# A change to a kernel

A Trainium2 kernel in raw Bass. Each change is traced through the code before it is run; then its result is given, and at the end why.

## The inputs

The reference program's inputs, by name, type and shape:

~~~text
x: float32 [6250, 256]
src: int32 [200000]
dst: int32 [200000]
L0_gnn_W: float32 [256, 256]
L0_gnn_b: float32 [256]
L0_mix_Wqkv: float32 [768, 256]
L0_mix_ln1_g: float32 [256]
L0_mix_ln1_b: float32 [256]
L0_mix_W1: float32 [256, 256]
L0_mix_b1: float32 [256]
L0_mix_W2: float32 [256, 256]
L0_mix_b2: float32 [256]
L0_mix_ln2_g: float32 [256]
L0_mix_ln2_b: float32 [256]
L0_ffn_gate_w: float32 [256, 8]
L0_ffn_gate_b: float32 [8]
L0_ffn_w1: float32 [8, 256, 1024]
L0_ffn_b1: float32 [8, 1024]
L0_ffn_w2: float32 [8, 1024, 256]
L0_ffn_b2: float32 [8, 256]
~~~

## The kernel

This version passes the check below. Parts that the changes do not touch are left out, as marked.

~~~python
from contextlib import ExitStack
import numpy as np
import concourse.bass as bass
from concourse import mybir
ALU = mybir.AluOpType
ACT = mybir.ActivationFunctionType
F32 = mybir.dt.float32
F32R = mybir.dt.float32r
BF16 = mybir.dt.bfloat16
F16 = mybir.dt.float16
I32 = mybir.dt.int32
AX = mybir.AxisListType
P = 128
N = 6250
C = 256
CH = C // P
E = 200000
NBLK = -(-N // P)
# ... lines 19 to 36 left out
NKV = -(-NBLK // KVB)
# ... lines 38 to 69 left out
def wait(eng, sem, value):
    if isinstance(value, int) and value <= 0:
        return
    eng.wait_ge(sem, value)
# ... lines 74 to 81 left out
def build(nc, x, srcR, dstR, dstF, gW, gb, WqkvT, ln1g, ln1b, W1T, b1, W2T, b2, ln2g, ln2b, gateW, gateb,
          w1, fb1, w2, fb2, out):
    feats = nc.dram_tensor("node_features", (NPAD, ROW), F32, kind="Internal").ap()
    with ExitStack() as top:
# ... lines 86 to 92 left out
        ident = sb("ident", [P, P])
# ... lines 94 to 131 left out
        w1t_sb = sb("w1t_sb", [P, CH, C])
# ... lines 133 to 135 left out
        cols = {k: sb("col_" + k, [P, CH]) for k in ("b1", "ln1g", "ln1b")}
# ... lines 137 to 145 left out
def prepare(nc, sb, ps, sem, g):
    (x, dstR, dstF, acc, res, halves, item_chunk, item_dst, place_in, item_block, ncol, rstd, nmr, dinv, headmask,
     ident, col, eps_ln, wq_sb, w1t_sb, w2t_sb, dma_w, consts, v1, sqd) = (g[k] for k in (
        "x", "dstR", "dstF", "acc", "res", "halves", "item_chunk", "item_dst", "place_in", "item_block", "ncol",
        "rstd", "nmr", "dinv", "headmask", "ident", "col", "eps_ln", "wq_sb", "w1t_sb", "w2t_sb", "dma_w",
# ... lines 151 to 166 left out
    with ExitStack() as st:
# ... lines 168 to 245 left out
        def _(sp):
# ... lines 247 to 255 left out
            sp.dma_start(w1t_sb[:], g["W1T"].rearrange("(k p) c -> p k c", p=P)).then_inc(dma_w, 16)
# ... lines 257 to 264 left out
            with nc.allow_non_contiguous_dma("small per-feature columns"):
                for k in ("b1", "ln1g", "ln1b"):
                    sp.dma_start(g["cols"][k][:], g[k].rearrange("(k p) -> p k", p=P)).then_inc(dma_w, 16)
            sp.wait_ge(dma_w, 16 * 13)
        @block.gpsimd
        def _(pool):
# ... lines 271 to 275 left out
            nc.gpsimd.memset(ident[:], 0.0).then_inc(consts, 1)
            pool.wait_ge(consts, 6)
            nc.gpsimd.affine_select(below[:], below[:], [[1, P]], ALU.is_gt, 0.0, 0, -1).then_inc(consts, 1)
            nc.gpsimd.affine_select(ident[:], ident[:], [[-1, P]], ALU.not_equal, 1.0, 0, 1).then_inc(consts, 1)
# ... lines 280 to 526 left out
        def _(s):
            s.wait_ge(consts, 8)
            nc.scalar.activation(spare[:], eps_ln[:], ACT.Sqrt)
            def root(i):
                w = slice(STD[i][0] * GR, STD[i][1] * GR)
                s.wait_ge(stat, w.stop)
                nc.scalar.activation(rstd[:, w], mv[:, w, 1], ACT.Sqrt, bias=eps_ln[:]).then_inc(std_ok, 1)
# ... lines 534 to 572 left out
        def _(t_):
# ... lines 574 to 591 left out
            def transposes(t):
# ... lines 593 to 595 left out
                for b in bs:
                    for a in range(CH):
                        mm = pe.transpose(p_tr[t % 2][:, b % 2 * CH + a, :], res[:, b, a * P:(a + 1) * P], ident[:])
# ... lines 599 to 661 left out
def edges_to_output(nc, sb, ps, sem, g):
    (srcR, dstR, acc, res, node16, item_chunk, item_dst, place_in, item_block, ncol, sqd, rstd, nmr, kvz, ident, col,
     wq_sb, w1t_sb, w2t_sb, dma_w, v1, headmask) = (g[k] for k in (
        "srcR", "dstR", "acc", "res", "halves", "item_chunk", "item_dst", "place_in", "item_block", "ncol", "sqd", "rstd",
        "nmr", "kvz", "ident", "col", "wq_sb", "w1t_sb", "w2t_sb", "dma_w", "v1", "headmask"))
# ... lines 667 to 671 left out
    first_mix = NKV
# ... lines 673 to 691 left out
    with ExitStack() as st:
# ... lines 693 to 703 left out
        x1n = work.take("x1n", [P, C])
        x1r = work.take("x1r", [P, 2, C])
        x1T = work.take("x1T", [P, CH, P])
        gT = work.take("gT", [P, CH, P])
# ... lines 708 to 737 left out
        slot_lo, slot_hi = work.take("slot_lo", [P, RGM], I32), work.take("slot_hi", [P, RGM], I32)
        low_part = work.take("low_part", [P, NS])
        node_f, gone = work.take("node_f", [P, NS]), work.take("gone", [P, NS])
        routed = Space(nc, g["mix_at"], mix_end)
        hbuf_at = -(-routed.at // 32) * 32
        xT = routed.take("xT_r", [P, XT, 2 * CH, P])
        one_hi = routed.take("one_hi_r", [P, 2, RGM, NS], BF16)
        lg, cand, cur = routed.take("lg", G8), routed.take("cand", G8), routed.take("cur", G8)
        routed.at += 2 * 2 * P * 4 - 3 * 4 * RGM * EXP
        assert NBUF * CAPE * 4 <= routed.at - hbuf_at
        hbuf = nc.alloc_sbuf_tensor_at("hbuf", [P, NBUF, CAPE], F32, offset=hbuf_at)
        rows_at = -(-routed.at // 32) * 32
        rows = routed.take("rows", [P, 2, RT, ROW])
        one_lo = nc.alloc_sbuf_tensor_at("one_lo_r", [P, 2, RGM, P], BF16, offset=rows_at)
        node_of = nc.alloc_sbuf_tensor_at("node_of", [P, 2, RGM, 2, NS], BF16, offset=rows_at + 4 * RGM * P)
        assert 4 * RGM * P + 8 * RGM * NS <= 8 * RT * ROW
        edges = Space(nc, g["halves_at"], g["halves_end"])
        w1h, w1l = edges.take("w1h", [P, CH, F], F32R), edges.take("w1l", [P, CH, F], F32R)
        w2raw = edges.take("w2raw", [P, FT, C])
        fb2_b = edges.take("fb2_b", [P, EXP, C])
        xe, yv = edges.take("xe", [P, 2, C]), edges.take("yv", [P, NBUF, C])
        lists = Space(nc, late_at, late_end)
        w1raw = lists.take("w1raw", [P, CH, F])
        bTh, bTl = lists.take("bTh", [P, CH, CAPE], F32R), lists.take("bTl", [P, CH, CAPE], F32R)
        assert 4 * CH * F <= 2 * NBLK * 2 * VI
        nodes = Space(nc, g["nodes_at"], g["nodes_end"])
        hTh, hTl = nodes.take("hTh", [P, FT, RT * P], F32R), nodes.take("hTl", [P, FT, RT * P], F32R)
        w2h, w2l = nodes.take("w2h", [P, FT, C], F32R), lists.take("w2l", [P, FT, C], F32R)
        finite = edges.take("finite", [P, NBUF, C], I32)
        kept, oo = edges.take("kept", [P, NBUF, C]), edges.take("oo", [P, 2, C])
        fbias = edges.take("fbias", [P, 2, C])
        p_b = [ps(f"p_b{i}", [P, 512], st) for i in range(2)]
        p_m = ps("p_m", [P, 512], st)
        p_s = ps("p_s", [P, 512], st)
        p_t = ps("p_t", [P, 4, P], st)
        p_q = ps("p_q", [P, 4, P], st)
        p_nd = ps("p_nd", [P, CH, 2 * P], st)
        p_y = ps("p_y", [P, 512], st)
# ... lines 776 to 782 stand in the diff
        DENSE_AT = 2
        EDGES_AT = 4
        LASTSTEP = (NV + 1) * SPV + X2_AT + 2
        e_t = [p_t, p_q]
        e_f = [*p_b, p_m, p_nd[:].rearrange("p a c -> p (a c)")]
        e_y = [p_s, p_y]
        turned_rows, p_l, p_in, p_map = p_t, p_q[:].rearrange("p a c -> p (a c)"), e_f[3], p_y
        edge_rows, coded_rows, coded, turned_codes, codes_ok = (sem(n, st) for n in (
            "edge_rows", "coded_rows", "coded", "turned_codes", "codes_ok"))
        iota_ok, one_src_ok, one_edge_ok, built, filled = (sem(n, st) for n in (
            "iota_ok", "one_src_ok", "one_edge_ok", "built", "filled"))
        dense_ok, high_moved, moved, sel_ok, combined, added, started, biased, positive_ok = (sem(n, st) for n in (
            "dense_ok", "high_moved", "moved", "sel_ok", "combined", "added", "started", "biased", "positive_ok"))
        kx_ok, kxT_ok, kr_ok, kv_act, k_ok, kvz_st = (sem("k_" + n, st) for n in ("xn", "xnT", "kr", "act", "k", "z"))
        xn_ok, xnT_ok, q_rel, q_exp, qT_ok, den_ok = (sem("m_" + n, st) for n in (
            "xn", "xnT", "qrel", "qexp", "qT", "den"))
        t_mul, t_add, s_st1, var1, roots = (sem("m_" + n, st) for n in (
            "tmul", "tadd", "st1", "var1", "roots"))
        x1n_ok, x1T_ok, gelu_ok = (sem("m_" + n, st) for n in ("x1n", "x1T", "gelu"))
        s_st2, var2, yn_ok, fin = (sem("m_" + n, st) for n in ("st2", "var2", "yn", "fin"))
        ln1b_in, bias_sum, x1_scaled, x1_row, y_sum = (sem("m_" + n, st) for n in (
            "ln1b", "biassum", "x1scaled", "x1row", "ysum"))
        (lg_ok, mean_ps, centred, x2_ok, var_ok, std, cols_ok, turned, xT_ok, l_ps, dv, bn_ok, e_ok, e_act,
         oh_ok, cum, one_lo_ok, one_hi_ok, low_node, high_node, mapped, scaled, slots_ok) = (sem("r_" + n, st) for n in (
            "lg", "mean", "centred", "x2", "var", "std", "cols", "turned", "xT", "lps", "dv", "bn", "e",
            "eact", "oh", "cum", "onelo", "onehi", "lownode", "highnode", "mapped", "scaled", "slots"))
        d_w1, d_w2 = sem("d_w1", st), sem("d_w2", st)
        sent = [sem(f"e_sent{i}", st) for i in range(2)]
        dma_x2 = sem("dma_x2", st)
        (bh_ok, bl_ok, f1_ps, r_ok, hi_ok, lo_ok, f2_ps, pb_ok, y_ok, fin_ok, sign_ok, kept_ok, sum_ok, o_ok,
         w1h_ok, w1l_ok, w2h_ok, w2l_ok) = (sem("e_" + n, st) for n in (
            "bh", "bl", "f1", "r", "hi", "lo", "f2", "pb", "y", "fin", "sign", "kept", "sum", "o", "w1h", "w1l",
            "w2h", "w2l"))
        block = st.enter_context(nc.Block())
        def step_of(q):
            return q * MIX_STEPS // NHALF
        def halves_at(step):
            return [q for q in range(step * NHALF // MIX_STEPS, min((step + 2) * NHALF // MIX_STEPS + 1, NHALF))
                    if step_of(q) == step]
        def steps_by(it, k):
            return step_of(it * PER + k) + 1
        def route_step(j):
            return max(MIX_STEPS + 8 + j * ((NV - MIX_PERIODS) * SPV) // NBLK, (j + 27) * SPV + X2_AT + 1)
        def routes_at(step):
            return [j for j in range(NBLK) if route_step(j) == step]
        def dense_range(j):
            n = SPV - DENSE_AT
            return range(max(j - DENSE_AT, 0) * NBLK // n, max(j - DENSE_AT + 1, 0) * NBLK // n)
        def kv_turned(b):
            return steps_by(b // KVB, b % KVB * KSTEP)
        def kv_made(b):
            return steps_by(b // KVB, b % KVB * KSTEP + 2)
        def kv_summed(b):
            return kv_made(b + 1)
        def x_turned(b):
            return steps_by(first_mix + b, X_AT)
# ... lines 839 to 849 stand in the diff
            return tile[:, bass.ds(b, 1), 0:C].rearrange("p a c -> p (a c)")
        def size(gi):
            return RB[gi + 1] - RB[gi]
        def blocks(gi):
            return slice(RB[gi], RB[gi + 1])
        def pairs(gi):
            return range(RB[gi] // 2, -(-RB[gi + 1] // 2))
        def blocks_of(t):
            return range(2 * t, min(2 * t + 2, NBLK))
        def nrows(t):
            return P if t < RT - 1 else LASTR
        def halves(e):
            if isinstance(e, int) and e == 0:
                return [(0, 0), (1, 0), (0, 1), (1, 1)] + [(j, h) for j in range(2, FT) for h in range(2)]
            return [(j, h) for j in range(FT) for h in range(2)]
        def both_at(e, j):
            return max(c for c, (i, h) in enumerate(halves(e)) if i == j) + 1
        def w1_piece(w, q):
            n = F * CH // PC
            return w[:, q * n // F, q * n % F:q * n % F + n]
        def w2_piece(w, q):
            return w[:, q * FT // PC:(q + 1) * FT // PC, :]
        def all_experts(eng, expert):
            for e in range(2):
                expert(e, e, True)
            with eng.Fori(1, EXP // 2 - 1) as it:
                for u in range(2):
                    expert(it * 2 + u, u, True)
            expert(EXP - 2, 0, True)
            expert(EXP - 1, 1, False)
        def wait_rows(eng, e, u, t):
            if u == 0:
                wait_apart(eng, gathered[t], e * 8 + 16, dma_fb, 32)
            else:
                rows_of_edges = 16 * (CROWS[t + 1] - CROWS[t]) if t + 1 < len(CROWS) else 0
                wait_apart(eng, arrived[t], e * 8 + 8 + rows_of_edges, dma_fb, 32)
        def load_w1(sp, e):
            sp.dma_start(w1raw[:], w1[bass.ds(e, 1)].rearrange("e (k p) f -> p (e k) f", p=P)).then_inc(d_w1, 16)
# ... lines 888 to 921 left out
                    sp.wait_ge(w2l_ok, e * PC + PC)
                    load_w2(sp, e + 1)
            all_experts(sp, expert)
        @block.gpsimd
        def _(pool):
            nc.gpsimd.iota(iota4[:], [[1, P], [0, IB]], 0, 0, allow_small_or_imprecise_dtypes=True).then_inc(iota_ok, 1)
            def edges_of(q):
                wait(pool, coded_rows, q)
                nc.gpsimd.indirect_dma_start(src_e[:], None, srcR,
                                             bass.IndirectOffsetOnAxis(item_chunk[:, q:q + 1], 0)
                                             ).then_inc(edge_rows, 16)
                nc.gpsimd.indirect_dma_start(dst_e[:], None, dstR,
                                             bass.IndirectOffsetOnAxis(item_chunk[:, q:q + 1], 0)
                                             ).then_inc(edge_rows, 16)
            def finish(c, n):
                if n == 0:
                    pool.wait_ge(yn_ok, c + 1)
                    nc.gpsimd.tensor_tensor(yn[:], yn[:], g["bias_b"]["ln2g"][:], ALU.mult).then_inc(fin, 1)
                if n == 1:
                    pool.wait_ge(fin, c * 3 + 1)
                    nc.gpsimd.tensor_tensor(yn[:], yn[:], g["bias_b"]["ln2b"][:], ALU.add).then_inc(fin, 1)
                if n == 2:
                    pool.wait_ge(fin, c * 3 + 2)
                    nc.gpsimd.tensor_tensor(dyn(res, c), dyn(res, c), yn[:], ALU.add).then_inc(fin, 1)
            def row_scaled(c):
                pool.wait_ge(x1n_ok, c + 1)
                wait(pool, y_sum, c - 1)
                nc.gpsimd.tensor_tensor(x1r[:, c % 2, :], x1n[:], g["bias_b"]["ln1g"][:], ALU.mult
                                        ).then_inc(x1_scaled, 1)
            def row_biased(c):
                pool.wait_ge(x1_scaled, c + 1)
                nc.gpsimd.tensor_tensor(x1r[:, c % 2, :], x1r[:, c % 2, :], g["bias_b"]["b2"][:], ALU.add
                                        ).then_inc(x1_row, 1)
            def step(s):
                T, j = divmod(s, SPV)
                if T % 2 == 1 and j == EDGES_AT and (T + 3) // 2 < NGRP:
                    edges_of((T + 3) // 2)
# ... lines 959 to 970 stand in the diff
            for q in range(2):
                edges_of(q)
            pool.wait_ge(bias_sum, 1)
            for n in range(LASTSTEP):
                step(n)
            def load_rows(e):
                for t in range(RT):
                    r, k = nrows(t), e * RT + t
                    nc.gpsimd.indirect_dma_start(
                        rows[0:r, e % 2, t, :], None, feats, bass.IndirectOffsetOnAxis(slot_row[0:r, k:k + 1], 0)
                        ).then_inc((gathered if e % 2 == 0 else arrived)[t], 16)
            pool.wait_ge(slots_ok, 2)
            pool.wait_ge(dma_out, 16 * NFEAT)
            load_rows(0)
            pool.wait_ge(dma_x2, 16 * NX2)
            if CAPE > CAP:
                nc.gpsimd.memset(bTh[:, :, CAP:CAPE].bitcast(F32), 0.0).then_inc(pads, 1)
                nc.gpsimd.memset(bTl[:, :, CAP:CAPE].bitcast(F32), 0.0).then_inc(pads, 1)
            nc.gpsimd.memset(hTh[:, :, CAPE:RT * P].bitcast(F32), 0.0).then_inc(pads, 1)
            nc.gpsimd.memset(hTl[:, :, CAPE:RT * P].bitcast(F32), 0.0).then_inc(pads, 1)
            load_rows(1)
            def store(e, t):
                r, k = nrows(t), e * RT + t
                pool.wait_ge(o_ok, k + 1)
                nc.gpsimd.indirect_dma_start(
                    out, bass.IndirectOffsetOnAxis(slot_node[0:r, k:k + 1], 0), oo[0:r, t % 2, :], None,
                    bounds_check=N - 1, oob_is_err=False).then_inc(sent[t % 2], 16)
            for e in range(EXP):
                for t in range(RT):
                    store(e, t)
                if e + 2 < EXP:
                    load_rows(e + 2)
            for q in range(2):
                pool.wait_ge(sent[q], 16 * EXP * RT // 2)
        @block.tensor
        def _(t_):
            pe = nc.tensor
            t_.wait_ge(dma_w, 16 * NDMA_W)
            def build(n):
                t_.wait_ge(one_src_ok, n + 1)
                t_.wait_ge(one_edge_ok, n + 1)
                wait(t_, filled, n - 1)
                for u in range(IB):
                    mm = pe.matmul(p_b[n % 2][:, u * HI2:(u + 1) * HI2], one_src[:, n % ONER, :, u],
                                   one_edge[:, n % ONER, :, u], start=True, stop=True)
                mm.then_inc(built, 1)
            def dense(k, j):
                for h in dense_range(j):
                    if h == 0:
                        t_.wait_ge(filled, (k + 1) * SPV)
                        wait(t_, moved, k)
                    mm = pe.matmul(p_m[:], adj[:, k % 2, h, :], node16[:, h, :], start=(h == 0), stop=(h == NBLK - 1))
                    if h == NBLK - 1:
                        mm.then_inc(dense_ok, 1)
            def combine(k):
                t_.wait_ge(moved, k + 1)
                t_.wait_ge(sel_ok, 2 * k + 2)
                wait(t_, added, 2 * k)
                t_.wait_ge(codes_ok, min(k // 2 + 2, NGRP))
                for a in range(2):
                    mm = pe.matmul(p_s[:, a * C:(a + 1) * C], sel[:, a, :], rows_v[:], start=True, stop=True)
                mm.then_inc(combined, 1)
            def turn_codes(q):
                t_.wait_ge(coded, 2 * q + 2)
                wait(t_, added, 4 * q - 4)
                for a in range(2):
                    mm = pe.transpose(p_s[:, a * P:(a + 1) * P], code_e[:, a, :], ident[:])
# ... lines 1038 to 1044 stand in the diff
                t_.wait_ge(xnT_ok, b + 1)
                wait(t_, qT_ok, b)
                for m in range(CH):
                    for a in range(CH):
                        pe.matmul(p_q[:, m, :], wq_sb[:, a, m * P:(m + 1) * P], xnT[:, a, :],
                                       start=(a == 0), stop=(a == CH - 1))
            def attention(b):
                t_.wait_ge(qT_ok, b + 1)
                if b == 0:
                    t_.wait_ge(kvz_st, 2 * CH)
                wait(t_, t_mul, b * CH)
                for a in range(CH):
# ... lines 1057 to 1072 stand in the diff
                wait(t_, y_sum, b)
                for a in range(CH):
                    pe.matmul(p_y[:, 0:C], gT[:, a, :], w2t_sb[:, a, :], start=(a == 0), stop=(a == CH - 1))
            def kv_transposes(b):
                t_.wait_ge(kx_ok, b + 1)
                wait(t_, kxT_ok, b)
                for a in range(CH):
                    pe.transpose(p_t[:, a, :], xn[:, 0, a * P:(a + 1) * P], ident[:])
            def kv_products(b):
                t_.wait_ge(kxT_ok, b + 1)
                wait(t_, k_ok, b)
                for a in range(CH):
                    pe.matmul(p_kv, xnT[:, a, :], wq_sb[:, a, C:3 * C], start=(a == 0), stop=(a == CH - 1))
            def kv_sums(b, u, rows, first, last):
                t_.wait_ge(k_ok, b + 1)
                for a in range(CH):
                    pe.matmul(p_kk[a][:, 0:P + 2], kf[0:rows, u, a * P:(a + 1) * P], v1[0:rows, u, a, :],
                                   start=first, stop=last)
            def kv_half(it, k):
                b, part = it * KVB + k // KSTEP, k % KSTEP
                if part == 0 and b < NBLK:
                    kv_transposes(b)
                if part == 2:
                    if 0 < b <= NBLK:
                        kv_sums(b - 1, (b - 1) % 2, LAST if b == NBLK else P, b == 1, b == NBLK)
                    if b < NBLK:
                        kv_products(b)
            def mix_half(it, k):
# ... lines 1101 to 1118 stand in the diff
                    it, k = divmod(q, PER)
                    if it < NKV:
                        kv_half(it, k)
                    else:
                        mix_half(it, k)
                if 1 <= T <= NV:
                    dense(T - 1, j)
                if 2 <= T and j == COMBINE_AT:
                    combine(T - 2)
                if T % 2 == 1 and T + 1 < NV and j == TURN_AT:
                    turn_codes((T + 1) // 2)
                for r in routes_at(s):
                    for gi in range(NG - 1):
                        if r == PLACES_AT[gi]:
                            places(gi)
                    route(r)
                if T < NV:
                    build(s)
            def means():
                t_.wait_ge(const3, 1)
                for a in range(CH):
                    mm = pe.matmul(p_in[:, 0:EXP], ones_f[:], gate_sb[:, a, :], start=(a == 0),
                                   stop=(a == CH - 1))
                mm.then_inc(mean_ps, 1)
            def turn(t):
                t_.wait_ge(x2_ok, blocks_of(t)[-1] + 1)
                wait(t_, xT_ok, t)
                for b in blocks_of(t):
                    for a in range(CH):
                        mm = pe.transpose(turned_rows[:, b % 2 * CH + a, :], res[:, b, a * P:(a + 1) * P], ident[:])
                mm.then_inc(turned, 1)
            def logits(t):
                gi = next(i for i in range(NG) if 2 * t < RB[i + 1])
                t_.wait_ge(xT_ok, t + 1)
                if t == 0:
                    t_.wait_ge(centred, CH)
                wait(t_, lg_ok, gi)
                for i, b in enumerate(blocks_of(t)):
# ... lines 1157 to 1203 left out
            def transposes(e, t):
# ... lines 1205 to 1207 left out
                for a in range(CH):
                    mm = pe.transpose(e_t[t % 2][:, a, 0:r], xe[0:r, t % 2, a * P:(a + 1) * P],
                                      ident[0:r, 0:r])
# ... lines 1211 to 1251 left out
            owners(NG - 1)
            assert -(-NH[0] // P) == 4 and RT == 8
            for t in range(4):
                transposes(0, t)
            all_experts(t_, expert)
        @block.scalar
        def _(s):
            s.wait_ge(dma_w, 16 * NDMA_W)
            def key_rows(b):
                if b > 0:
                    s.wait_ge(built, kv_turned(b - 1))
                nc.scalar.activation(xn[:, 0, :], dyn(res, b), ACT.Identity, scale=rstd[:, bass.ds(b, 1)],
                                     bias=nmr[:, bass.ds(b, 1)]).then_inc(kx_ok, 1)
            def keys_turned(b):
                s.wait_ge(built, kv_turned(b))
                if b > 0:
                    s.wait_ge(built, kv_made(b - 1))
                nc.scalar.copy(xnT[:], p_t[:, 0:CH, :]).then_inc(kxT_ok, 1)
                if b + 1 < NBLK:
                    key_rows(b + 1)
            def keys(b, u):
                s.wait_ge(built, kv_made(b))
                wait(s, kv_act, b * 2)
                nc.scalar.activation(kr[:], p_kv[:, 0:C], ACT.Relu, scale=-1.0).then_inc(kr_ok, 1)
                wait(s, k_ok, b - 1)
                if b > 1:
                    s.wait_ge(built, kv_summed(b - 2))
                nc.scalar.copy(v1[:, u, :, 0:P], p_kv[:, C:2 * C].rearrange("p (a c) -> p a c", a=CH)
                               ).then_inc(kv_act, 1)
                s.wait_ge(kr_ok, b + 1)
                nc.scalar.activation(ke[:, u, :], kr[:], ACT.Exp, scale=-1.0).then_inc(kv_act, 1)
            def normalised_t(c):
                s.wait_ge(roots, c * NEWTON + NEWTON)
                if c > 0:
                    s.wait_ge(built, x1_turned(c - 1))
                    s.wait_ge(x1_scaled, c)
                nc.scalar.activation(x1n[:], att[:].rearrange("p a c -> p (a c)"), ACT.Identity, scale=r12[:, 0:1],
                                     bias=nm12[:, 0:1]).then_inc(x1n_ok, 1)
            def x1_transposed(c):
                s.wait_ge(built, x1_turned(c))
                for a in range(CH):
                    nc.scalar.activation(x1T[:, a, :], p_t[:, a, :], ACT.Identity,
                                         scale=g["cols"]["ln1g"][:, a:a + 1], bias=g["cols"]["ln1b"][:, a:a + 1]
                                         ).then_inc(x1T_ok, 1)
# ... lines 1296 to 1302 stand in the diff
                nc.scalar.activation(yn[:], yn[:], ACT.Identity, scale=r12[:, 1:2], bias=nm12[:, 1:2]
                                     ).then_inc(yn_ok, 1)
            def x_normalised(b):
                if b > 1:
                    s.wait_ge(built, x_turned(b - 2))
                wait(s, t_add, b - 1)
                nc.scalar.activation(xn[:, b % 2, :], dyn(res, b), ACT.Identity, scale=rstd[:, bass.ds(b, 1)],
                                     bias=nmr[:, bass.ds(b, 1)]).then_inc(xn_ok, 1)
            def x_transposed(b):
                s.wait_ge(built, x_turned(b))
                if b > 0:
                    s.wait_ge(built, queries_made(b - 1))
                nc.scalar.copy(xnT[:], p_t[:, 0:CH, :]).then_inc(xnT_ok, 1)
            def queries(b):
                s.wait_ge(built, queries_made(b))
                wait(s, q_exp, b)
                nc.scalar.activation(qr[:], p_q[:, 0:CH, :], ACT.Relu, scale=-1.0).then_inc(q_rel, 1)
                s.wait_ge(q_rel, b + 1)
                wait(s, qT_ok, b)
                nc.scalar.activation(qe[:], qr[:], ACT.Exp, scale=-1.0).then_inc(q_exp, 1)
            def kv_half(it, k):
                b, part = divmod(it * PER + k, KSTEP)
                if part == 0 and 0 < b <= NBLK:
                    keys(b - 1, (b - 1) % 2)
                if part == 1 and b < NBLK:
                    keys_turned(b)
                if part == 0 and b == NBLK + 1:
                    s.wait_ge(built, kv_turned(NBLK - 1))
                    x_normalised(0)
            def mix_half(it, k):
# ... lines 1333 to 1350 stand in the diff
                               .rearrange("p h (u r) -> p h u r", r=2),
                               p_b[n % 2][:, 0:IB * HI2].rearrange("p (u h r) -> p h u r", u=IB, r=2)).then_inc(filled, 1)
            def move(k):
                s.wait_ge(dense_ok, k + 1)
                wait(s, combined, k)
                nc.scalar.activation(rows_v[:], p_m[:, 0:C], ACT.Copy, scale=float(1 << UNIT_EXP)).then_inc(high_moved, 1)
            def codes_out(q):
                s.wait_ge(turned_codes, q + 1)
                nc.scalar.copy(codes[:, q % 2], p_s[:, 0:2 * P].rearrange("p (a i) -> p a i", a=2)).then_inc(codes_ok, 1)
            def copy(t):
                k = len(blocks_of(t)) * CH
                s.wait_ge(turned, t + 1)
                wait(s, l_ps, 2 * (t - XT + 1))
                nc.scalar.copy(xT[:, t % XT, 0:k], turned_rows[:, 0:k, :]).then_inc(xT_ok, 1)
            def node_low(gi):
                q, k = gi % 2, size(gi)
                s.wait_ge(one_hi_ok, gi + 1)
                wait(s, mapped, gi - 1)
                m = k - 1 if gi == NG - 1 else k
                nc.scalar.activation(node_of[:, q, 0:m, 0, :], one_hi[:, q, 0:m, :], ACT.Copy, scale=node_lo[:, 0:1]
                                     ).then_inc(low_node, 1)
                if m < k:
                    nc.scalar.activation(node_of[:, q, m:k, 0, :], one_hi[:, q, m:k, :], ACT.Copy,
                                         scale=node_lo[:, NBLK - 1:NBLK]).then_inc(low_node, 1)
            def root(gi):
                k = size(gi)
                s.wait_ge(var_ok, gi + 1)
                nc.scalar.activation(sdg[:, 0:k], veps[:, 0:k], ACT.Sqrt).then_inc(std, 1)
            def exponent(gi):
                q, k = gi % 2, size(gi)
                s.wait_ge(e_ok, gi + 1)
                nc.scalar.activation(ex[:, q, 0:k], ex[:, q, 0:k], ACT.Exp).then_inc(e_act, 1)
            def scale(t):
                for b in blocks_of(t):
                    s.wait_ge(bn_ok, b + 1)
                    s.wait_ge(turned, t + 1)
                    nc.scalar.activation(res[:, b, 0:C], res[:, b, 0:C], ACT.Copy, scale=dinv[:, b:b + 1]
                                         ).then_inc(scaled, 1)
            def normalise(e, u, t):
# ... lines 1390 to 1392 left out
                nc.scalar.activation(xe[0:r, t % 2, :], rows[0:r, u, t, 0:C], ACT.Identity,
                                     scale=rows[0:r, u, t, C + 1:C + 2], bias=rows[0:r, u, t, C:C + 1]
# ... lines 1395 to 1421 left out
            def expert(e, u, more):
                for c, (j, h) in enumerate(halves(e)):
                    wait_apart(s, f1_ps, e * 2 * FT + c + 1, dma_fb, 32)
                    wait_apart(s, lo_ok, e * FT + max(j - NBUF + 1, 0), dma_fb, 32)
                    nc.scalar.activation(hbuf[:, j % NBUF, h * NH[0]:h * NH[0] + NH[h]], e_f[c % 4][:, 0:NH[h]],
                                         ACT.Relu, bias=fb1_sb[:, bass.ds(e, 1), j]).then_inc(r_ok, 1)
# ... lines 1428 to 1516 left out
        def _(v):
# ... lines 1518 to 1579 left out
            def queries(b):
                v.wait_ge(q_exp, b + 1)
                if b > 0:
                    v.wait_ge(built, attended(b - 1))
                nc.vector.scalar_tensor_tensor(qT[:], p_q[:, 0:CH, :], 0.0, qe[:], ALU.max, ALU.add
                                               ).then_inc(qT_ok, 1)
            def attention(b, n):
                if n == 0:
                    v.wait_ge(built, attended(b))
                    nc.vector.tensor_scalar(den[:], p_nd[:, :, P:P + P // DH], EPS_ATTN, None, ALU.add
                                            ).then_inc(den_ok, 1)
                    v.wait_ge(den_ok, 2 * b + 1)
                    nc.vector.reciprocal(den[:], den[:]).then_inc(den_ok, 1)
                if n == 1:
                    v.wait_ge(den_ok, 2 * b + 2)
                    wait(v, x1n_ok, b)
                    for a in range(CH):
                        heads = "p (h d) -> p h d"
                        nc.vector.tensor_tensor(att[:, a, :].rearrange(heads, d=DH),
                                                p_nd[:, a, 0:P].rearrange(heads, d=DH),
                                                den[:, a, :].rearrange("p (h d) -> p h d", d=1)
                                                .broadcast_to([P, P // DH, DH]), ALU.mult).then_inc(t_mul, 1)
                if n == 2:
                    v.wait_ge(t_mul, b * CH + CH)
                    t2 = att[:].rearrange("p a c -> p (a c)")
                    nc.vector.tensor_tensor(t2, t2, xn[:, b % 2, :], ALU.add).then_inc(t_add, 1)
# ... lines 1606 to 1612 left out
            def norm2(b, n):
                if n == 0:
# ... lines 1615 to 1617 left out
                    V.tensor_tensor(yn[:], p_y[:, 0:C], x1r[:, b % 2, :], ALU.add).then_inc(y_sum, 1)
                    v.wait_ge(y_sum, b + 1)
# ... lines 1620 to 1623 left out
            def both_roots(it, i):
                c = it - first_mix - 1
# ... lines 1626 to 1639 left out
                                           ).then_inc(roots, 1)
                elif i % 3 == 2:
                    V.tensor_tensor(t, w, r, ALU.mult).then_inc(roots, 1)
                elif i % 3 == 0:
                    V.scalar_tensor_tensor(t, t, -0.5, r, ALU.mult, ALU.mult).then_inc(roots, 1)
                else:
                    V.scalar_tensor_tensor(r, t, 1.5, r, ALU.add, ALU.mult).then_inc(roots, 1)
            def keys_of(b, u):
                v.wait_ge(kv_act, b * 2 + 2)
                if b > 1:
                    v.wait_ge(built, kv_summed(b - 2))
                nc.vector.scalar_tensor_tensor(kf[:, u, :], p_kv[:, 0:C], 0.0, ke[:, u, :], ALU.max, ALU.add
                                               ).then_inc(k_ok, 1)
            def kv_half(it, k):
                b, part = divmod(it * PER + k, KSTEP)
                if part == 1 and 0 < b <= NBLK:
                    keys_of(b - 1, (b - 1) % 2)
            def keys_summed():
                v.wait_ge(built, kv_summed(NBLK - 1))
                for a in range(CH):
                    nc.vector.tensor_tensor(kvz[:, a, 0:P], p_kk[a][:, 0:P], headmask[:], ALU.mult).then_inc(kvz_st, 1)
                    nc.vector.tensor_scalar(kvz[:, a, P:P + P // DH],
                                            headmask[:].rearrange("p (h d) -> p h d", d=DH)[:, :, 0],
                                            p_kk[a][:, P:P + 1], None, ALU.mult).then_inc(kvz_st, 1)
            def mix_half(it, k):
                b = it - first_mix
                if b == 0 and k == 0:
                    keys_summed()
                if 0 <= b - 1 < NBLK:
                    for n, at in enumerate((2, 2, 3)):
                        if k == at:
                            attention(b - 1, n)
                    for n, at in enumerate((3, 3)):
                        if k == at:
                            norm1(b - 1, n)
                if 0 <= b - 3 < NBLK:
                    for n, at in enumerate((1, 1)):
                        if k == at:
                            norm2(b - 3, n)
                if 0 <= b - 1 < NBLK + 2:
                    for i in range(NEWTON):
                        if k == 4 + i // 6:
                            both_roots(it, i)
                if k == 10 and b < NBLK:
                    queries(b)
            def chain(ins):
                n[0] += 1
                ins.then_inc(dv, 1)
            def chained():
                v.wait_ge(dv, n[0])
            def over_e(a, k):
                return a.rearrange("p (b e) -> p b e", e=1).broadcast_to([P, k, EXP])
            def over_b(a, k):
                return a.rearrange("p (b e) -> p b e", b=1).broadcast_to([P, k, EXP])
            def over(a, k, m):
                return a.rearrange("p (b e) -> p b e", e=1).broadcast_to([P, k, m])
            def counts(k, m):
                return col[:, 0:m].rearrange("p (b e) -> p b e", b=1).broadcast_to([P, k, m])
            def x2(b):
                v.wait_ge(added, 2 * min(b + 26, NV))
                v.wait_ge(fin, 3 * b + 3)
                V.scalar_tensor_tensor(acc[:, b % ACCR, :], acc[:, b % ACCR, :], 0.0, ncol[:], ALU.max, ALU.mult
                                       ).then_inc(positive_ok, 1)
                v.wait_ge(positive_ok, b + 1)
                V.scalar_tensor_tensor(res[:, b, 0:C], res[:, b, 0:C], sqd[:, b:b + 1], acc[:, b % ACCR, :], ALU.mult, ALU.add
                                       ).then_inc(x2_ok, 1)
            def stats(gi, b):
                v.wait_ge(x2_ok, b + 1)
                V.bn_stats(stt[:, gi % 2, b - RB[gi], :], res[:, b, 0:C]).then_inc(bn_ok, 1)
            def mean(gi, b):
                v.wait_ge(bn_ok, b + 1)
                chain(V.bn_aggr(mvg[:, gi % 2, b - RB[gi], :], stt[:, gi % 2, b - RB[gi], :]))
            def normal(gi, i):
                q, k, w = gi % 2, size(gi), blocks(gi)
                r, mv, ve, t = inv[:, 0:k], mvg[:, q, 0:k], veps[:, 0:k], tmp[:, 0:k]
                if i == 0:
                    chained()
                    V.scalar_tensor_tensor(ve, deg2[:, w], EPS, mv[:, :, 1], ALU.mult, ALU.add).then_inc(var_ok, 1)
                if i == 1:
                    v.wait_ge(std, gi + 1)
                    chain(V.reciprocal(r, sdg[:, 0:k]))
                if i == 2:
                    v.wait_ge(var_ok, gi + 1)
                    chained()
# ... lines 1724 to 1983 left out
def kernel(**inputs):
# ... lines 1985 to 1992 left out
    given = {
# ... lines 1994 to 1999 left out
        "W1T": a["L0_mix_W1"].T, "b1": a["L0_mix_b1"], "W2T": a["L0_mix_W2"].T, "b2": a["L0_mix_b2"],
# ... lines 2001 to 2012 left out
~~~

## The check

Each version is built for the chip and then run in the instruction-level simulator with its race detector on. The run must end, and the outputs must be finite and agree with the reference within bounds. A version can fail by a data race, a semaphore race, a deadlock, NaN or inf, wrong values, a read of memory that it has not written, or a refusal by the build. The simulator fills memory that was never written with NaN and refuses most reads of bytes that still belong to an earlier tile. The race detector takes semaphore waits and drains, with what follows from them, as order. Queue order serves between TensorE's matmuls and transposes, except in the row-tile case below; on another engine it does not order a compute instruction's write after an earlier compute instruction's read, whatever the distance. It also counts as data races, when nothing orders them, two engines on one PSUM bank and 32-partition quadrant, reads included; two matmuls from different row tiles of one tiling mode into one bank and quadrant; and two Pool instructions in which different Q7 cores both read or both write the same 16 partitions, the cores being counted from each operand's start partition. A wait on an engine's compute instruction covers its earlier compute instructions. Most reads of SBUF or PSUM bytes last written under another tensor's name are refused, padding included.

## Change 1, to the kernel above

~~~diff
--- before.py
+++ after.py
@@ -776,7 +776,7 @@
         p_kv = p_q[:].rearrange("p a c -> p (a c)")
         p_kk = [p_nd[:].rearrange("p a c -> p (a c)"), p_y[:]]
         KSTEP = PER // KVB
-        X_AT, Q_AT, Y_AT, A_AT = 0, 4, 9, 11
+        X_AT, A_AT, T_AT, Q_AT, H_AT, Y_AT = 0, 0, 2, 4, 5, 10
         NEWTON = 2 + 3 * 3 + 1
         MIX_STEPS = MIX_PERIODS * SPV
         MOVE_AT, SEL_AT, START_AT, COMBINE_AT, ADD_AT, X2_AT, TURN_AT, COPY_AT, CODE_AT = 0, 2, 4, 5, 7, 8, 9, 11, 13
@@ -839,11 +839,11 @@
         def queries_made(b):
             return steps_by(first_mix + b, Q_AT)
         def attended(b):
-            return steps_by(first_mix + b, A_AT)
+            return steps_by(first_mix + b + 1, A_AT)
         def x1_turned(b):
-            return steps_by(first_mix + b + 1, Y_AT)
+            return steps_by(first_mix + b + 2, T_AT)
         def hidden_made(b):
-            return steps_by(first_mix + b + 2, Q_AT)
+            return steps_by(first_mix + b + 2, H_AT)
         def output_made(b):
             return steps_by(first_mix + b + 2, Y_AT)
         def dyn(tile, b):
@@ -959,12 +959,12 @@
                 for q in halves_at(s):
                     it, k = divmod(q, PER)
                     c = it - first_mix - 1
-                    if 0 <= c - 2 < NBLK and 7 <= k < 10:
-                        finish(c - 2, k - 7)
-                    if k == 9 and 0 <= c < NBLK:
+                    if 0 <= c - 2 < NBLK and 8 <= k < 11:
+                        finish(c - 2, k - 8)
+                    if k == 11 and 0 <= c < NBLK:
                         row_scaled(c)
-                    if k == 10 and 0 <= c < NBLK:
-                        row_biased(c)
+                    if k == 0 and 0 <= c - 1 < NBLK:
+                        row_biased(c - 1)
             pool.wait_ge(ln1b_in, 16)
             nc.gpsimd.tensor_tensor(g["bias_b"]["b2"][:], g["bias_b"]["b2"][:], x1r[:, 1, :], ALU.add
                                     ).then_inc(bias_sum, 1)
@@ -1038,7 +1038,7 @@
                 mm.then_inc(turned_codes, 1)
             def transposes_x(b):
                 t_.wait_ge(xn_ok, b + 1)
-                wait(t_, x1T_ok, (b - 1) * CH)
+                wait(t_, x1T_ok, (b - 2) * CH)
                 for a in range(CH):
                     pe.transpose(p_t[:, a, :], xn[:, b % 2, a * P:(a + 1) * P], ident[:])
             def queries(b):
@@ -1057,16 +1057,16 @@
                     pe.matmul(p_nd[:, a, 0:P + P // DH], qT[:, a, :], kvz[:, a, :], start=True, stop=True)
             def transposes_x1(b):
                 t_.wait_ge(x1n_ok, b + 1)
-                t_.wait_ge(xnT_ok, min(b + 2, NBLK))
-                wait(t_, gelu_ok, b * CH)
+                t_.wait_ge(xnT_ok, min(b + 3, NBLK))
                 for a in range(CH):
                     pe.transpose(p_t[:, a, :], x1n[:, a * P:(a + 1) * P], ident[:])
             def hidden(b):
                 t_.wait_ge(x1T_ok, b * CH + CH)
-                t_.wait_ge(xnT_ok, min(b + 3, NBLK))
+                wait(t_, gelu_ok, b * CH)
+                wait(t_, y_sum, b)
                 for m in range(CH):
                     for a in range(CH):
-                        pe.matmul(p_t[:, m, :], w1t_sb[:, a, m * P:(m + 1) * P], x1T[:, a, :],
+                        pe.matmul(p_y[:, C + m * P:C + m * P + P], w1t_sb[:, a, m * P:(m + 1) * P], x1T[:, a, :],
                                        start=(a == 0), stop=(a == CH - 1))
             def output(b):
                 t_.wait_ge(gelu_ok, b * CH + CH)
@@ -1101,18 +1101,16 @@
                 b = it - first_mix
                 if k == X_AT and b < NBLK:
                     transposes_x(b)
-                if k == Q_AT:
-                    if 0 <= b - 2 < NBLK:
-                        hidden(b - 2)
-                    if b < NBLK:
-                        queries(b)
-                if k == Y_AT:
-                    if 0 <= b - 2 < NBLK:
-                        output(b - 2)
-                    if 0 <= b - 1 < NBLK:
-                        transposes_x1(b - 1)
-                if k == A_AT and b < NBLK:
-                    attention(b)
+                if k == A_AT and 0 <= b - 1 < NBLK:
+                    attention(b - 1)
+                if k == T_AT and 0 <= b - 2 < NBLK:
+                    transposes_x1(b - 2)
+                if k == Q_AT and b < NBLK:
+                    queries(b)
+                if k == H_AT and 0 <= b - 2 < NBLK:
+                    hidden(b - 2)
+                if k == Y_AT and 0 <= b - 2 < NBLK:
+                    output(b - 2)
             def step(s):
                 T, j = divmod(s, SPV)
                 for q in halves_at(s):
@@ -1296,7 +1294,7 @@
             def gelu(c):
                 s.wait_ge(built, hidden_made(c))
                 for a in range(CH):
-                    nc.scalar.activation(gT[:, a, :], p_t[:, a, :], ACT.Gelu, bias=g["cols"]["b1"][:, a:a + 1]
+                    nc.scalar.activation(gT[:, a, :], p_y[:, C + a * P:C + a * P + P], ACT.Gelu, bias=g["cols"]["b1"][:, a:a + 1]
                                          ).then_inc(gelu_ok, 1)
             def normalised_y(c):
                 s.wait_ge(roots, (c + 2) * NEWTON + NEWTON)
@@ -1333,18 +1331,18 @@
                 b = it - first_mix
                 if k == 1 and b < NBLK:
                     x_transposed(b)
-                if k == 5 + 2 * (b % 2) and 0 <= b - 2 < NBLK:
+                if k == 3 and 0 <= b - 2 < NBLK:
+                    x1_transposed(b - 2)
+                if k == 6 + 2 * (b % 2) and 0 <= b - 2 < NBLK:
                     gelu(b - 2)
-                if k == 7 - 2 * (b % 2) and b < NBLK:
+                if k == 8 - 2 * (b % 2) and b < NBLK:
                     queries(b)
-                if k == 6 and 0 <= b - 3 < NBLK:
+                if k == 7 and 0 <= b - 3 < NBLK:
                     normalised_y(b - 3)
-                if k == 8 and 0 <= b - 1 < NBLK:
+                if k == 9 and b + 1 < NBLK:
+                    x_normalised(b + 1)
+                if k == 10 and 0 <= b - 1 < NBLK:
                     normalised_t(b - 1)
-                if k == 10 and 0 <= b - 1 < NBLK:
-                    x1_transposed(b - 1)
-                if k == 11 and b + 1 < NBLK:
-                    x_normalised(b + 1)
             def fill(n):
                 s.wait_ge(built, n + 1)
                 nc.scalar.copy(adj[:, n // SPV % 2, :, n % SPV * 2 * IB:(n % SPV + 1) * 2 * IB]
~~~

### Trace

1. The hunks in the diff's order.
- Constants: A_AT 11→0, new T_AT=2 and H_AT=5, Y_AT 9→10; Q_AT stays 4.
- Step helpers: `attended` moves to period b+1, k=0; `x1_turned` to b+2, k=2; `hidden_made` to b+2, k=5.
- Pool: `finish` at k=8..10, `row_scaled` at k=11, `row_biased(c - 1)` at k=0 of the next period (x1r, x1_scaled, x1_row).
- PE waits: `transposes_x` waits x1T_ok (b-2)*CH; `transposes_x1` waits xnT_ok min(b+3,NBLK) and drops gelu_ok; `hidden` writes p_y columns 256..511 instead of p_t, with gelu_ok b*CH and y_sum b.
- PE order: attention(b-1), transposes_x1(b-2) and hidden(b-2) get their own places.
- ACT: gelu reads p_y; the ACT calls take new k.

Below, NBLK=49, CH=2, NEWTON=12, and "period b" is it = first_mix+b.

2. Does p_t keep one owner at a time? In period b, PE writes it at k=0 (`transposes_x(b)`) and ACT reads it at k=1. PE writes it again at k=2 (`transposes_x1(b-2)`) and ACT reads it at k=3.
- Middle trip, b=10: `transposes_x(10)` waits x1T_ok 16, which is blocks 0..7. Block 7 was turned in period 9, so this is the last reader.
- `transposes_x1(8)` waits xnT_ok min(11,49)=11, which is `x_transposed(10)`, the k=1 reader.
- First trips: `transposes_x(1)` skips the x1T_ok wait, but `xn_ok, b + 1` = 2 comes from `x_normalised(1)` at period 0, k=9, after `x_transposed(0)` in ACT order.
- Period 49 has no `transposes_x`. `transposes_x1(47)` waits x1n_ok 48, made by `normalised_t(47)` at period 48, k=10, after `x1_transposed(46)` at k=3. The check lets that wait cover earlier ACT reads. `transposes_x1(48)` is alike with x1n_ok 49, from period 49, k=10, after `x1_transposed(47)`.
- Afterwards `turn(0)` writes p_t as turned_rows. PE's `output(48)` already waited gelu_ok 98, which follows `x1_transposed(48)` on ACT.

3. p_y now holds two results. Could PE, ACT and DVE meet in that bank, whose columns do not separate them by the Trainium skill's PSUM page?
- `hidden(b)` waits y_sum b, so DVE's read `V.tensor_tensor(yn[:], p_y[:, 0:C], ...)` for b-1 is finished before PE writes.
- `gelu(b)` waits built at hidden_made(b), and that build follows hidden(b) on PE. ACT therefore also follows norm2(b-1).
- `output(b)` waits `gelu_ok, b * CH + CH`, so both ACT reads are finished before PE touches the bank again.
- norm2's wait is in left-out lines; its value helper `output_made` is steps_by at the moved Y_AT, and the left-out lines are unchanged.

For b=0 both new waits vanish, but p_y was p_kk[1]. PE's `attention(0)`, in period 1, waited `kvz_st, 2 * CH` = 4, every read in `keys_summed`; hidden(0) is in period 2. The three engines stay apart.

4. Does accumulation survive sharing? The PSUM page says a first matmul clears written bits over the whole bank in its quadrants, leaving data. `hidden` runs m=0: a=0, a=1, then m=1: a=0, a=1. Each group is complete before the next starts, and `output` starts after both. No unfinished sum is cut. Columns 256+128+128=512 fill exactly one 2 KiB bank, and the operands keep their dtypes. Values are unchanged.

5. Attention one period boundary later. `attention(b)` waits qT_ok b+1 (DVE, period b, k=10) and t_mul b*CH, so block b-1's reads of p_nd are over. DVE's `attention(b-1, 0)` at k=2 waits built at steps_by(first_mix+b, 0), two halves earlier. DVE `queries(b)` overwrites qT after `attended(b-1)`, at k=0 of its own period. Block 48's attention falls in period 49, which exists because the schedule reaches period 51. This is consistent.

6. SBUF buffers rewritten.
- x1n: `normalised_t(c)` in period c+1, k=10 waits `built, x1_turned(c - 1)`, which is period c+1, k=2, and x1_scaled c. Both readers of block c-1 are covered.
- x1T: `x1_transposed(c)` waits x1_turned(c), period c+2, k=2; hidden(c-1) was period c+1, k=5, earlier on PE.
- gT: `gelu(c)` waits period c+2, k=5, after output(c-1) at period c+1, k=10.
- xn: `x_normalised(b+1)` at k=9 waits t_add b, which includes attention(b-1), the last reader of that slot, and x_turned(b-1).
- xnT: `x_transposed(b)` still waits queries_made(b-1).
- att: `attention(b,1)` waits x1n_ok b.
- r12 and nm12: normalised_y at k=7 still precedes normalised_t at k=10, as 6 preceded 8. The waits of the root writer are partly left out, but attention's x1n_ok wait covers both readers while blocks last.

7. Pool. `row_scaled(c)` in period c+1, k=11 waits x1n_ok c+1 (k=10) and y_sum c-1, so norm2(c-2), the former reader of x1r[c%2], is done. `row_biased(c)` follows at period c+2, k=0, behind x1_scaled c+1. norm2(c) runs in period c+3, k=1. The last, row_biased(48), is period 50, inside the range. `finish(48)` ends at period 51, k=10 instead of 9. NHALF is left out; should it cut period 51 short of k=10, fin would stop at 146 and `x2(48)` would wait for 147. Other code indexes whole periods of PER, and nothing printed suggests a cut.

8. Is there a cycle through built? PE's build(s) follows the halves of step s, so PE must not wait for ACT work that needs the same step's build. New short path: PE k=0, ACT k=1, PE k=2 waiting xnT_ok. The kv phase has this same spacing of two halves: part 0 kv_transposes, part 1 keys_turned, part 2 kv_products waiting kxT_ok. Since step_of is a single linear map and kv runs it 49 times, two halves landing in one step would already hang there, unless a rare phase was missed. The others are no shorter: 2→3→5, 5→6 or 8→10, 4→6 or 8→10→12. ACT's k=7 needs roots from DVE k=4,5, which need norm1 at k=3. hidden(b)'s y_sum b comes from norm2 at k=1 of its own period, which depends on period b+1's output at k=10 and earlier Pool work. All edges point backward.

9. Weighing: no unordered access and no cycle is found in the printed lines. The riskiest new access is hidden's write into p_y beside DVE's read and gelu's read; `wait(t_, y_sum, b)` closes the first, and output's gelu_ok wait the second. Remaining doubt is the left-out NHALF and the step spacing, either of which would give a hang. The forecast is a pass.

Verdict before the run: it passes the check (chance of passing: 86 in 100).

### Result

The version passed the check.

## Why change 1 passed

A near version failed with a data race:

~~~text
PsumBankConflict: PSUM bank conflict (core 0): Activation READ(p_t) and the earlier PE WRITE(p_t) both use PSUM bank 4, partitions 0-31, and nothing orders them: the earlier instruction is PE instruction #1946 and engine Activation is only synchronized with PE instructions through #1944.
Prior Instruction I-5564 :  PE Matmult out=[dt.float32@p_t_set+128:[[512, 128], [1, 128]]] in=[dt.float32@ident_set:[[128, 128], [1, 128]], dt.float32@xn_m_1520_set+128:[[512, 128], [1, 128]]] start_tensor_calc=True stop_tensor_calc=True is_transpose=True tile_size=(128, 128) tile_position=(0, 0) 
[cut]
~~~

From that version to this one (the hunks that bear on the fault; 3 others are left out):

~~~diff
--- before.py
+++ after.py
@@ -777,5 +777,5 @@
         p_kk = [p_nd[:].rearrange("p a c -> p (a c)"), p_y[:]]
         KSTEP = PER // KVB
-        X_AT, Q_AT, Y_AT, T_AT, A_AT = 0, 4, 10, 11, 11
+        X_AT, A_AT, T_AT, Q_AT, H_AT, Y_AT = 0, 0, 2, 4, 5, 10
         NEWTON = 2 + 3 * 3 + 1
         MIX_STEPS = MIX_PERIODS * SPV
@@ -840,9 +840,9 @@
             return steps_by(first_mix + b, Q_AT)
         def attended(b):
-            return steps_by(first_mix + b, A_AT)
+            return steps_by(first_mix + b + 1, A_AT)
         def x1_turned(b):
-            return steps_by(first_mix + b + 1, T_AT)
+            return steps_by(first_mix + b + 2, T_AT)
         def hidden_made(b):
-            return steps_by(first_mix + b + 2, Q_AT)
+            return steps_by(first_mix + b + 2, H_AT)
         def output_made(b):
             return steps_by(first_mix + b + 2, Y_AT)
@@ -1039,5 +1039,5 @@
             def transposes_x(b):
                 t_.wait_ge(xn_ok, b + 1)
-                wait(t_, xnT_ok, b)
+                wait(t_, x1T_ok, (b - 2) * CH)
                 for a in range(CH):
                     pe.transpose(p_t[:, a, :], xn[:, b % 2, a * P:(a + 1) * P], ident[:])
@@ -1058,12 +1058,14 @@
             def transposes_x1(b):
                 t_.wait_ge(x1n_ok, b + 1)
-                wait(t_, gelu_ok, b * CH)
+                t_.wait_ge(xnT_ok, min(b + 3, NBLK))
                 for a in range(CH):
-                    pe.transpose(p_t[:, CH + a, :], x1n[:, a * P:(a + 1) * P], ident[:])
+                    pe.transpose(p_t[:, a, :], x1n[:, a * P:(a + 1) * P], ident[:])
             def hidden(b):
                 t_.wait_ge(x1T_ok, b * CH + CH)
+                wait(t_, gelu_ok, b * CH)
+                wait(t_, y_sum, b)
                 for m in range(CH):
                     for a in range(CH):
-                        pe.matmul(p_t[:, CH + m, :], w1t_sb[:, a, m * P:(m + 1) * P], x1T[:, a, :],
+                        pe.matmul(p_y[:, C + m * P:C + m * P + P], w1t_sb[:, a, m * P:(m + 1) * P], x1T[:, a, :],
                                        start=(a == 0), stop=(a == CH - 1))
             def output(b):
@@ -1100,17 +1102,14 @@
                 if k == X_AT and b < NBLK:
                     transposes_x(b)
-                if k == Q_AT:
-                    if 0 <= b - 2 < NBLK:
-                        hidden(b - 2)
-                    if b < NBLK:
-                        queries(b)
-                if k == Y_AT:
-                    if 0 <= b - 2 < NBLK:
-                        output(b - 2)
-                if k == T_AT:
-                    if 0 <= b - 1 < NBLK:
-                        transposes_x1(b - 1)
-                if k == A_AT and b < NBLK:
-                    attention(b)
+                if k == A_AT and 0 <= b - 1 < NBLK:
+                    attention(b - 1)
+                if k == T_AT and 0 <= b - 2 < NBLK:
+                    transposes_x1(b - 2)
+                if k == Q_AT and b < NBLK:
+                    queries(b)
+                if k == H_AT and 0 <= b - 2 < NBLK:
+                    hidden(b - 2)
+                if k == Y_AT and 0 <= b - 2 < NBLK:
+                    output(b - 2)
             def step(s):
                 T, j = divmod(s, SPV)
@@ -1290,5 +1289,5 @@
                 s.wait_ge(built, x1_turned(c))
                 for a in range(CH):
-                    nc.scalar.activation(x1T[:, a, :], p_t[:, CH + a, :], ACT.Identity,
+                    nc.scalar.activation(x1T[:, a, :], p_t[:, a, :], ACT.Identity,
                                          scale=g["cols"]["ln1g"][:, a:a + 1], bias=g["cols"]["ln1b"][:, a:a + 1]
                                          ).then_inc(x1T_ok, 1)
@@ -1331,18 +1330,18 @@
             def mix_half(it, k):
                 b = it - first_mix
-                if k == 0 and 0 <= b - 2 < NBLK:
-                    x1_transposed(b - 2)
                 if k == 1 and b < NBLK:
                     x_transposed(b)
-                if k == 5 + 2 * (b % 2) and 0 <= b - 2 < NBLK:
+                if k == 3 and 0 <= b - 2 < NBLK:
+                    x1_transposed(b - 2)
+                if k == 6 + 2 * (b % 2) and 0 <= b - 2 < NBLK:
                     gelu(b - 2)
-                if k == 7 - 2 * (b % 2) and b < NBLK:
+                if k == 8 - 2 * (b % 2) and b < NBLK:
                     queries(b)
-                if k == 8 and 0 <= b - 3 < NBLK:
+                if k == 7 and 0 <= b - 3 < NBLK:
                     normalised_y(b - 3)
-                if k == 9 and 0 <= b - 1 < NBLK:
+                if k == 9 and b + 1 < NBLK:
+                    x_normalised(b + 1)
+                if k == 10 and 0 <= b - 1 < NBLK:
                     normalised_t(b - 1)
-                if k == 10 and b + 1 < NBLK:
-                    x_normalised(b + 1)
             def fill(n):
                 s.wait_ge(built, n + 1)
~~~

The likeliest break was `p_t`: one bank, filled by PE twice per period and drained by ACT. The deciding rule, stated by the check and by the Trainium skill's PSUM page, is that two engines may not touch one bank and quadrant together, even in different columns.

The near version split `p_t` by columns. Its `transposes_x(b)` waited only `t_.wait_ge(xn_ok, b + 1)` and `wait(t_, xnT_ok, b)`, both met by ACT work of the period before, while ACT read `p_t[:, CH + a, :]` in `x1_transposed(b - 2)` at k=0 of the same period, waiting only for the transposes at `T_AT` = 11 of the period before. The message names a PE write at `p_t_set+128` from `xn` at +128, which fits `transposes_x` of an even block with a=1 (`kv_transposes` has the same operands, but the printed hunks do not change it); the ACT read is likely `x1_transposed`. ACT was ordered only through #1944, the write is #1946.

Here `wait(t_, x1T_ok, (b - 2) * CH)` holds `transposes_x(b)` until blocks up to b-3 are read, and `x1_transposed(b - 2)` comes after this period's k=2 transposes. `t_.wait_ge(xnT_ok, min(b + 3, NBLK))` holds `transposes_x1` until `x_transposed` has drained the bank. `hidden` moved to `p_y`, behind `wait(t_, y_sum, b)`; `output` waits `gelu_ok`.

On a chip. No chip run of this version is shown, and a pass in the simulator leaves that open.

The trace in hindsight. The forecast was right. Step 2 decided it: at b=10 the waits are `x1T_ok` 16 and `xnT_ok` 11, and the tail through blocks 47 and 48 is closed by `x1n_ok` 48 and 49. Step 3 closed the shared `p_y`. Step 7 left the value of NHALF open, and step 8 argued from the key phase's spacing without the left-out step constants; the pass settles both doubts for these sizes, in the simulator. Step 3's remark on norm2's wait also rested on left-out lines.

To carry over. When transposes and their drains are rescheduled within one PSUM bank, check that every PE write waits for the other engine's latest read of the same bank and quadrant, whatever its columns; separate columns do not replace that wait.
